# A change to a kernel

A Trainium2 kernel in Tile. Each change is traced through the code before it is run; then its result is given, and at the end why.

## The inputs

From the reference program:

~~~python
kernel_name = 'mk_adj_preln_d2_adj_512_5e125e'
~~~

The reference program's inputs, by name, type and shape:

~~~text
x: float32 [128, 128, 512]
adj: float32 [128, 128, 128]
L0_gnn_W1: float32 [1024, 512]
L0_gnn_b1: float32 [1024]
L0_gnn_gamma: float32 [1024]
L0_gnn_beta: float32 [1024]
L0_gnn_W2: float32 [512, 1024]
L0_gnn_b2: float32 [512]
L1_gnn_W: float32 [512, 1024]
~~~

## The kernel

This version passes the check below.

~~~python
from contextlib import ExitStack
import concourse.bass as bass
import concourse.tile as tile
from concourse import mybir
from concourse._compat import with_exitstack
FP = mybir.dt.float32
FR = mybir.dt.float32r
AF = mybir.ActivationFunctionType
ALU = mybir.AluOpType
AX = mybir.AxisListType
PSUM = bass.MemoryType.PSUM
DRAM = bass.MemoryType.DRAM
EPS_LN = 1e-5
EPS_DEG = 1e-6
TINY = 1.1754943508222875e-38
DOWN = 1.0 - 2.0**-13
ONE_UP = 1.0 + 2.0**-12
@with_exitstack
def gnn_kernel(
    ctx: ExitStack,
    tc: tile.TileContext,
    x: bass.AP,
    adj: bass.AP,
    w1t: bass.AP,
    b1: bass.AP,
    gamma: bass.AP,
    beta: bass.AP,
    w2t: bass.AP,
    b2: bass.AP,
    wt: bass.AP,
    out: bass.AP,
):
    nc = tc.nc
    N, C, D = x.shape
    DH = w1t.shape[1]
    P = 128
    B = 32
    Q = P // B
    KD, KH = D // P, DH // P
    assert C == P and D == 512 and DH == 2 * D
    ADD, SUB, MUL, MAX, AND = ALU.add, ALU.subtract, ALU.mult, ALU.max, ALU.bitwise_and
    copy = nc.scalar.activation
    HALVES = slice(0, 512), slice(512, 1024)
    const = ctx.enter_context(tc.tile_pool(name="const", bufs=1))
    left = ctx.enter_context(tc.tile_pool(name="left", bufs=1))
    pool = ctx.enter_context(tc.tile_pool(name="pool", bufs=1))
    dram = ctx.enter_context(tc.tile_pool(name="dram", bufs=3, space=DRAM))
    psum = ctx.enter_context(tc.tile_pool(name="psum", bufs=6, space=PSUM))
    def bank(name):
        return psum.tile([P, 512], FP, tag="w", name=name)
    def small_bank(name):
        return psum.tile([P, 512], FP, tag="n", name=name, bufs=2)
    b1_bc = const.tile([P, DH], FP, name="b1_bc")
    b2_bc = const.tile([P, D], FP, name="b2_bc")
    c0 = const.tile([P, D], FP, name="c0")
    gb = const.tile([P, 2, KH], FP, name="gb")
    eps = const.tile([P, 1], FP, name="eps")
    eps_root = const.tile([P, 1], FP, name="eps_root")
    nc.vector.memset(eps, EPS_LN)
    class Half:
        def __init__(self, name):
            self.name = name
            self.raw = const.tile([P, KD, 512], FP, tag=name + "d", name=name + "r")
            self.h, self.l = (const.tile([P, KD, 512], FP, tag=name + m, name=name + m).bitcast(FR)
                              for m in "hl")
            self.d = None
        def up(self, i, eng=nc.scalar):
            t = self.raw[:, 2 * i : 2 * i + 2]
            if eng is nc.scalar:
                copy(t, t, AF.Copy, scale=4096.0)
            else:
                eng.tensor_scalar(t, t, 4096.0, None, MUL)
        def high(self, i):
            c = slice(2 * i, 2 * i + 2)
            copy(self.h[:, c], self.raw[:, c], AF.Copy, scale=DOWN / 4096.0)
        def low(self, i):
            c = slice(2 * i, 2 * i + 2)
            nc.vector.scalar_tensor_tensor(self.l[:, c], self.h[:, c], -4096.0, self.raw[:, c], MUL, ADD)
        def rest(self, i, eng=nc.vector):
            if self.d is None:
                self.d = const.tile([P, KD, 512], FP, tag=self.name + "d", name=self.name + "d").bitcast(FR)
            c = slice(2 * i, 2 * i + 2)
            eng.tensor_tensor(self.d[:, c], self.l[:, c], self.h[:, c], SUB)
    w1, w2, w3 = ([Half(f"w{n}{i}") for i in range(2)] for n in (1, 2, 3))
    def load_w1(half, i):
        src = w1t.rearrange("(k p) h -> p k h", p=P)
        c = slice(2 * i, 2 * i + 2)
        nc.sync.dma_start(out=w1[half].raw[:, c], in_=src[:, c, HALVES[half]])
    def load_w2(half):
        src = w2t.rearrange("(j k a) o -> j a k o", j=Q, a=B)
        for j in range(Q):
            nc.sync.dma_start(out=w2[half].raw[B * j : B * (j + 1)],
                              in_=src[j, :, KD * half : KD * (half + 1)])
    def load_w3(half):
        src = wt.rearrange("(n j k a) o -> n j a k o", n=2, j=Q, a=B)
        for j in range(Q):
            nc.sync.dma_start(out=w3[half].raw[B * j : B * (j + 1)], in_=src[1 - half, j])
    def scale_w2(k, eng):
        t = w2[k // KD].raw[:, k % KD]
        if eng is nc.scalar:
            copy(t, t, AF.Copy, scale=vector_of(1, k))
        else:
            eng.tensor_scalar(t, t, vector_of(1, k), None, MUL)
    def load_bias(dst, src):
        nc.sync.dma_start(out=dst, in_=src.partition_broadcast(P))
    def load_affine():
        for j in range(Q):
            for i, v in enumerate((beta, gamma)):
                nc.gpsimd.dma_start(
                    out=gb[B * j : B * (j + 1), i].rearrange("a (l m) -> a l m", m=2),
                    in_=v.rearrange("(l a) (j m) -> j a l m", a=B, j=Q)[j])
        nc.gpsimd.tensor_scalar(gb[:, 1], gb[:, 1], 4096.0, None, MUL)
    def vector_of(i, k):
        c = 2 * (k % 4) + k // 4
        return gb[:, i, c : c + 1]
    BETA = []
    def beta_row(k):
        if not BETA:
            BETA.append(bank("pc"))
        nc.tensor.matmul(BETA[0], vector_of(0, k).to_broadcast([P, P]), w2[k // KD].raw[:, k % KD],
                         start=(k == 0), stop=(k == KH - 1))
    def beta_out():
        nc.vector.tensor_copy(c0, BETA[0])
    X, ADJ, ADJB, ANT = {}, {}, {}, {}
    def load_blocks(dst, src, queue=nc.sync):
        for j in range(Q):
            queue.dma_start(
                out=dst[B * j : B * (j + 1)].rearrange("b (i a) -> b i a", a=B),
                in_=src.rearrange("(i b) (j a) -> j b i a", b=B, a=B)[j],
            )
    def load_x(g):
        X[g] = pool.tile([P, D], FP, tag="x", name="x_t", bufs=6)
        nc.sync.dma_start(out=X[g], in_=x[g])
    def load_adj(g):
        ADJ[g] = pool.tile([P, P], FP, tag="adj", name="adj_t")
        nc.sync.dma_start(out=ADJ[g], in_=adj[g])
    def load_adjb(g, queue=nc.sync):
        ADJB[g] = pool.tile([P, P], FP, tag="adjb", name="adjb", bufs=2)
        load_blocks(ADJB[g], adj[g], queue)
    STATS = {}
    def sums(key, src, junk, width, func=AF.Identity):
        STATS[key] = t = pool.tile([P, 8], FP, tag=f"st{key[0]}", name="st", bufs=2)
        copy(junk, src, func, accum_out=t[:, 0:1])
        copy(t[:, 1:2], t[:, 0:1], AF.Copy, scale=-1.0 / width)
    def spread(key, src, junk, width):
        t = STATS[key]
        copy(junk, src, AF.Square, bias=t[:, 1:2], accum_out=t[:, 2:3])
        copy(t[:, 3:4], t[:, 2:3], AF.Sqrt, bias=eps, scale=1.0 / width)
    def scales(g, kind):
        t = STATS[kind, g]
        nc.vector.reciprocal(t[:, 4:5], t[:, 3:4])
        nc.vector.tensor_tensor(t[:, 5:6], t[:, 1:2], t[:, 4:5], MUL)
    def normalise(key, dst, src, func):
        t = STATS.pop(key)
        copy(dst, src, func, bias=t[:, 5:6], scale=t[:, 4:5])
    SB, HT, S, DN, H0, Z, PZ, SPLIT = ({} for _ in range(8))
    def mean_operator(g):
        a = ADJ.pop(g)
        deg = pool.tile([P, 1], FP, tag="deg", name="deg", bufs=2)
        nc.vector.tensor_reduce(deg, a, AX.X, ADD)
        nc.vector.tensor_scalar(deg, deg, EPS_DEG, 1.0 / 4096.0, MAX, MUL)
        nc.vector.reciprocal(deg, deg)
        nc.vector.tensor_scalar(a, a, deg, None, MUL)
        ADJ[g] = a
    def mean_out(g):
        ANT[g] = trip_out(ADJ.pop(g), "an")
    def mean_in(g):
        d = ANT[g]
        ANT[g] = pool.tile([P, P], FP, tag="anb", name="anb")
        load_blocks(ANT[g], d)
    def mean_transpose(g):
        anb = ANT[g]
        full = pool.tile([P, P], FP, tag="ant", name="ant")
        nc.vector.transpose(full, anb)
        parts = pool.tile([P, 3, P], FP, tag="anp", name="anp").bitcast(FR)
        ANT[g] = h, l, d = [parts[:, i] for i in range(3)]
        copy(h, full, AF.Copy, scale=DOWN / 4096.0)
        def rest():
            nc.vector.scalar_tensor_tensor(l, h, -4096.0, full, MUL, ADD)
            nc.vector.scalar_tensor_tensor(d, h, -4097.0, full, MUL, ADD)
        SPLIT["an", g] = rest
    def mean_rest(g):
        SPLIT.pop(("an", g))()
    def incidence(g):
        HT[g] = at = pool.tile([P, P], FP, tag="ht", name="adjt")
        nc.vector.transpose(at, ADJB.pop(g))
        SB[g] = sb = pool.tile([P, P + 1], FP, tag="sb", name="sb")
        nc.vector.tensor_copy(sb[:, P : P + 1], at[:, 0:1])
        nc.vector.tensor_scalar(at, at, 0.0, None, ALU.not_equal)
        cnt = pool.tile([P, 1], FP, tag="cnt", name="cnt", bufs=2)
        nc.vector.tensor_reduce(cnt, at, AX.X, ADD)
        nc.vector.tensor_scalar(cnt, cnt, 1.0, None, MAX)
        nc.vector.reciprocal(cnt, cnt)
        nc.vector.tensor_scalar(sb[:, :P], at, cnt, None, MUL)
    def node_matrix(g):
        ps = small_bank("ps_s")
        nc.tensor.matmul(ps[:, : P + 1], HT.pop(g), SB.pop(g), start=True, stop=True)
        s = pool.tile([P, P + 1], FP, tag="s", name="s", bufs=4)
        copy(s, ps[:, : P + 1], AF.Copy)
        S[g] = s[:, :P]
        DN[g] = s[:, P : P + 1]
    def node_scale(g):
        inv = pool.tile([P, 1], FP, tag="inv", name="inv", bufs=2)
        w = DN[g]
        nc.vector.tensor_scalar(inv, w, TINY, None, MAX)
        nc.vector.reciprocal(inv, inv)
        DN[g] = dn = pool.tile([P, 2], FP, tag="dinv", name="dinv", bufs=6)
        nc.vector.scalar_tensor_tensor(dn[:, 0:1], w, 0.0, inv, ALU.is_gt, MUL)
        nc.vector.tensor_scalar(dn[:, 1:2], dn[:, 0:1], ONE_UP, None, MUL)
    def x_sums(g, tag="B"):
        H0[g] = pool.tile([P, D], FP, tag=tag, name="h0")
        sums((1, g), X[g], H0[g], D)
        spread((1, g), X[g], H0[g], D)
    def x_norm(g):
        normalise((1, g), H0[g], X[g], AF.Relu)
    def residual(g, eng=nc.gpsimd):
        eng.tensor_tensor(X[g], X[g], H0[g], ADD)
        eng.tensor_tensor(X[g], X[g], b2_bc, ADD)
    def conv1_nodes(g):
        PZ[g] = z = small_bank("pz")
        for k in range(KD):
            nc.tensor.matmul(z[:, k * P : (k + 1) * P], H0[g][:, k * P : (k + 1) * P], S[g],
                             start=True, stop=True)
    def conv1_high(g, early=False):
        if early:
            z = [left.tile([P, KD, P], FP, tag=f"h{i}", name="z") for i in (1, 2, 3)]
        else:
            z = left.tile([P, 3, KD, P], FP, tag="z", name="z")
            z = [z[:, i] for i in range(3)]
        z = [v.bitcast(FR) for v in z]
        h, l, d = (v.rearrange("p k c -> p (k c)") for v in z)
        pz = PZ.pop(g)
        copy(h, pz, AF.Copy, scale=DOWN)
        Z[g] = [lambda k, v=v: v[:, k, :] for v in z]
        def low():
            nc.vector.tensor_tensor(l, pz, h, SUB)
        def rest():
            nc.vector.scalar_tensor_tensor(d, h, 2.0**-12, l, MUL, SUB)
        PZ[g] = low, rest
    def conv1_low(g):
        PZ[g][0]()
    def conv1_rest(g):
        PZ.pop(g)[1]()
    def product(left, halves, main, name):
        kk = KD * len(halves)
        def right(m, k):
            return getattr(halves[k // KD], "hld"[m])[:, k % KD, :]
        pm, pd = bank(name + "m"), bank(name + "d")
        for i in range(2):
            for k in range(kk):
                nc.tensor.matmul(pm, left[i](k), right(i, k), start=(i == 0 and k == 0),
                                 stop=(i == 1 and k == kk - 1))
        main(pm)
        for k in range(kk):
            nc.tensor.matmul(pd, left[2](k), right(2, k), start=(k == 0),
                             stop=(k == kk - 1), skip_group_check=True)
        return pd
    R, PR, NT, N_LEFT, G, PG, PY, H3, H3T, H_LEFT, GB, PB, OP = ({} for _ in range(13))
    def conv1_weights(g, half):
        PR[g, half] = product(Z[g], w1[half : half + 1], lambda pm: PY.update({(g, half): pm}), "r")
    def conv1_main(g, half):
        if half == 0:
            R[g] = pool.tile([P, DH], FP, tag="r", name="r")
        copy(R[g][:, HALVES[half]], PY.pop((g, half)), AF.Copy, scale=DN[g][:, 1:2])
    def conv1_out(g, half, eng=nc.gpsimd):
        cols = HALVES[half]
        r, dn = R[g][:, cols], DN[g]
        nc.vector.scalar_tensor_tensor(r, PR.pop((g, half)), dn[:, 0:1], r, MUL, ADD)
        eng.tensor_tensor(r, r, b1_bc[:, cols], ADD)
    def inner_sums(g):
        sums((2, g), R[g], R[g], DH, AF.Relu)
        spread((2, g), R[g], pool.tile([P, DH], mybir.dt.bfloat16, tag="junk", name="junk"), DH)
    def inner_norm(g):
        normalise((2, g), R[g], R[g], AF.Identity)
    def trip_out(src, name):
        d = dram.tile(list(src.shape), FP, tag=name + "d", name=name + "_scratch")
        nc.sync.dma_start(out=d, in_=src)
        return d
    def trip_in(d, tag, name):
        width = d.shape[1]
        t = (left if tag == "t2" else pool).tile([P, Q, width // P, B], FP, tag=tag, name=name + "b")
        for j in range(Q):
            nc.sync.dma_start(out=t[B * j : B * (j + 1)].rearrange("b i k a -> b i (k a)"),
                              in_=d.rearrange("(i b) (j e) -> j b i e", b=B, j=Q)[j])
        return t
    def turned(t, tag, name):
        nt = left.tile([P, t.shape[2], P], FP, tag=tag, name=name + "t")
        nc.vector.transpose(nt.rearrange("p k (i b) -> p k i b", b=B),
                            t.rearrange("p i k a -> p k i a"))
        return nt
    def inner_out(g):
        NT[g] = trip_out(R.pop(g), "n")
    def inner_in(g):
        NT[g] = trip_in(NT[g], "t2", "n")
    def split_high(key, a, tags):
        h, l, d = ([list(a.shape), FP, tag, key[0] + m] for tag, m in zip(tags, "hld"))
        def part(shape, dtype, tag, name):
            return left.tile(shape, dtype, tag=tag, name=name).bitcast(FR)
        h = part(*h)
        copy(h, a, AF.Copy, scale=DOWN)
        def low(eng=nc.gpsimd):
            SPLIT[key] = part(*l)
            eng.tensor_tensor(SPLIT[key], a, h, SUB)
        def rest():
            low = SPLIT.pop(key)
            t = part(*d)
            nc.vector.scalar_tensor_tensor(t, h, 2.0**-12, low, MUL, SUB)
            return [lambda k, v=v: v[:, k] for v in (h, low, t)] if len(a.shape) > 2 else (h, low, t)
        return low, rest
    def inner_turn(g):
        NT[g] = turned(NT[g], "t1", "n")
    def inner_high(g):
        NT[g] = split_high(("n", g), NT[g], ("t3", "t2", "t1"))
    def inner_low(g, *eng):
        NT[g][0](*eng)
    def inner_rest(g):
        N_LEFT[g] = NT.pop(g)[1]()
    def conv2_weights(g):
        PG[g] = product(N_LEFT.pop(g), w2, lambda pm: PY.update({g: pm}), "g")
    def conv2_main(g):
        G[g] = t = pool.tile([P, D], FP, tag="A", name="g")
        copy(t, PY.pop(g), AF.Copy, scale=ONE_UP)
    def conv2_weights_out(g):
        nc.vector.tensor_tensor(G[g], PG.pop(g), G[g], ADD)
    def conv2_bias(g, eng=nc.gpsimd):
        eng.tensor_tensor(G[g], G[g], c0, ADD)
    def conv2_nodes(g):
        PY[g] = py = small_bank("py")
        nc.tensor.matmul(py, S.pop(g), G.pop(g), start=True, stop=True)
    def conv2_out(g):
        nc.vector.scalar_tensor_tensor(X[g], PY.pop(g), DN.pop(g)[:, 0:1], X[g], MUL, ADD)
    def layer1_sums(g):
        H3[g] = pool.tile([P, D], FP, tag="A", name="h3")
        sums((3, g), X[g], H3[g], D)
    def layer1_spread(g):
        spread((3, g), X[g], H3[g], D)
    def layer1_norm(g):
        normalise((3, g), H3[g], X[g], AF.Relu)
    def layer1_trip_out(g):
        H3T[g] = trip_out(H3.pop(g), "h")
    def layer1_trip_in(g):
        H3T[g] = trip_in(H3T[g], "hbt", "h")
    def layer1_turn(g):
        H3T[g] = turned(H3T[g], "h1", "h")
    def layer1_high(g):
        H3T[g] = split_high(("h", g), H3T[g], ("h2", "h3", "h1"))
    def layer1_low(g):
        H3T[g][0](nc.vector)
    def layer1_rest(g):
        H_LEFT[g] = H3T.pop(g)[1]()
    def layer1_mean(g):
        GB[g] = t = pool.tile([P, D], FP, tag="junk", name="gb_t")
        PB[g] = product(H_LEFT[g], w3[:1],
                        lambda pm: copy(t, pm, AF.Copy, scale=ONE_UP), "b")
    def layer1_mean_out(g):
        nc.vector.tensor_tensor(GB[g], PB.pop(g), GB[g], ADD)
    def layer1_mean_high(g):
        GB[g] = split_high(("b", g), GB[g], ("h2", "h3", "h1"))
    def layer1_mean_low(g):
        GB[g][0]()
    def layer1_mean_rest(g):
        GB[g] = GB[g][1]()
    def layer1_self(g):
        OP[g] = product(H_LEFT.pop(g), w3[1:], lambda pm: PB.update({g: pm}), "a")
    def layer1_self_main(g):
        o = pool.tile([P, D], FP, tag="hbt", name="o")
        copy(o, PB.pop(g), AF.Copy, scale=ONE_UP)
        OP[g] = o, OP[g]
    def aggregate(g):
        for i, (left, right) in enumerate(zip(ANT.pop(g), GB.pop(g))):
            nc.tensor.matmul(OP[g] if i == 2 else PB[g], left, right, start=False, stop=i > 0,
                             skip_group_check=True)
    def finish(g):
        o, pd = OP.pop(g)
        nc.vector.tensor_tensor(o, pd, o, ADD)
        nc.vector.scalar_tensor_tensor(o, o, 0.0, X.pop(g), MAX, ADD)
        nc.sync.dma_start(out=out[g], in_=o)
    def step(s, extra={}, done=()):
        def do(f, g, *a):
            if 0 <= g < N and f not in done:
                f(g, *a)
            for x in extra.get(f.__name__ + "".join(map(str, a)), ()):
                x()
        do(mean_in, s - 3)
        do(load_adj, s - 2)
        do(layer1_turn, s - 3)
        do(layer1_self_main, s - 4)
        do(layer1_high, s - 3)
        do(conv2_bias, s - 2)
        do(layer1_low, s - 3)
        do(layer1_rest, s - 3)
        do(finish, s - 4)
        do(load_x, s + 2)
        do(conv1_weights, s, 0)
        do(conv1_main, s, 0)
        do(conv1_out, s, 0)
        do(conv1_weights, s, 1)
        do(conv1_main, s, 1)
        do(node_matrix, s + 1)
        do(conv1_out, s, 1)
        do(conv2_nodes, s - 2)
        do(conv2_out, s - 2)
        do(conv1_nodes, s + 1)
        do(conv1_high, s + 1)
        do(inner_turn, s - 1)
        do(layer1_sums, s - 2)
        do(inner_high, s - 1)
        do(inner_low, s - 1)
        do(layer1_spread, s - 2)
        do(scales, s - 2, 3)
        do(conv1_low, s + 1)
        do(node_scale, s + 1)
        do(conv1_rest, s + 1)
        do(x_sums, s + 2)
        do(layer1_norm, s - 2)
        do(layer1_trip_out, s - 2)
        do(scales, s + 2, 1)
        do(layer1_mean, s - 3)
        do(layer1_mean_out, s - 3)
        do(layer1_mean_high, s - 3)
        do(layer1_mean_low, s - 3)
        do(x_norm, s + 2)
        do(residual, s + 2)
        do(mean_transpose, s - 3)
        do(layer1_self, s - 3)
        do(inner_sums, s)
        do(inner_rest, s - 1)
        do(layer1_trip_in, s - 2)
        do(mean_rest, s - 3)
        do(layer1_mean_rest, s - 3)
        do(scales, s, 2)
        do(incidence, s + 2)
        do(mean_operator, s - 2)
        do(mean_out, s - 2)
        do(inner_norm, s)
        do(inner_out, s)
        do(conv2_weights, s - 1)
        do(aggregate, s - 3)
        do(load_adjb, s + 4)
        do(inner_in, s)
        do(conv2_main, s - 1)
        do(conv2_weights_out, s - 1)
    def head():
        copy(eps_root, eps, AF.Sqrt)
        load_x(0)
        load_adjb(0, nc.scalar)
        for half in range(2):
            for i in range(2):
                load_w1(half, i)
        load_affine()
        load_x(1)
        load_adjb(1)
        load_bias(b1_bc, b1)
        for half in range(2):
            load_w2(half)
        load_bias(b2_bc, b2)
        load_x(2)
        load_adjb(2)
        load_adj(0)
        x_sums(0)
        w1[0].up(0)
        w1[0].high(0)
        scales(0, 1)
        x_norm(0)
        w1[0].up(1)
        w1[0].high(1)
        incidence(0)
        w1[0].low(0)
        node_matrix(0)
        node_scale(0)
        conv1_nodes(0)
        w1[0].low(1)
        w1[1].up(0)
        w1[1].high(0)
        w1[0].rest(0)
        conv1_high(0)
        conv1_low(0)
        conv1_rest(0)
        w1[0].rest(1)
        w1[1].up(1)
        w1[1].high(1)
        w1[1].low(0)
        x_sums(1, "A")
        scales(1, 1)
        w1[1].low(1)
        incidence(1)
        x_norm(1)
        conv1_weights(0, 0)
        conv1_main(0, 0)
        for k in range(2):
            beta_row(k)
            scale_w2(k, nc.scalar)
        w1[1].rest(0)
        w1[1].rest(1)
        node_matrix(1)
        node_scale(1)
        conv1_nodes(1)
        conv1_weights(0, 1)
        conv1_high(1, True)
        conv1_low(1)
        conv1_rest(1)
        conv1_main(0, 1)
        for k in range(2, 4):
            beta_row(k)
        conv1_weights(1, 0)
        conv1_out(0, 0, nc.vector)
        for k in range(2, 4):
            scale_w2(k, nc.vector)
        for i in range(2):
            w2[0].high(i)
        conv1_out(0, 1, nc.vector)
        load_adjb(3)
        load_w3(0)
        load_w3(1)
        for k in range(4, 8):
            beta_row(k)
        conv1_weights(1, 1)
        inner_sums(0)
        w2[0].low(0)
        w2[0].low(1)
        residual(0)
        for k in range(4, 6):
            scale_w2(k, nc.vector)
        scales(0, 2)
        inner_norm(0)
        inner_out(0)
        for k in range(6, 8):
            scale_w2(k, nc.vector)
        incidence(2)
        x_sums(2)
        scales(2, 1)
        w2[1].high(0)
        w2[1].low(0)
        x_norm(2)
        node_matrix(2)
        node_scale(2)
        conv1_nodes(2)
        w2[1].high(1)
        w2[1].low(1)
        conv1_high(2)
        conv1_low(2)
        conv1_rest(2)
        conv1_main(1, 0)
        conv1_main(1, 1)
        beta_out()
        inner_in(0)
        load_x(3)
        load_adjb(4)
        load_x(4)
        load_adjb(5)
        inner_turn(0)
        inner_high(0)
        w3[0].up(0)
        w3[0].high(0)
        conv1_out(1, 0, nc.vector)
        inner_low(0, nc.vector)
        conv1_out(1, 1, nc.vector)
        conv1_weights(2, 0)
        conv1_weights(2, 1)
        for i in range(2):
            w2[0].rest(i)
        residual(1)
        inner_sums(1)
        w2[1].rest(0)
        scales(1, 2)
        inner_norm(1)
        inner_out(1)
        w3[0].up(1)
        w3[0].high(1)
        w2[1].rest(1)
        inner_rest(0)
        conv2_weights(0)
        residual(2)
        incidence(3)
        x_sums(3)
        scales(3, 1)
        x_norm(3)
        node_matrix(3)
        node_scale(3)
        conv1_nodes(3)
        conv2_main(0)
        conv2_weights_out(0)
        conv2_bias(0, nc.vector)
        conv2_nodes(0)
        conv1_high(3, True)
        conv1_main(2, 0)
        conv1_main(2, 1)
        conv1_low(3)
        conv1_rest(3)
        conv1_weights(3, 0)
        conv1_weights(3, 1)
        inner_in(1)
        conv2_out(0)
        conv1_out(2, 0, nc.vector)
        layer1_sums(0)
        layer1_spread(0)
        inner_turn(1)
        conv1_out(2, 1, nc.vector)
        inner_high(1)
        scales(0, 3)
        inner_low(1, nc.vector)
        layer1_norm(0)
        layer1_trip_out(0)
        w3[0].low(0)
        w3[1].up(0)
        w3[1].high(0)
        inner_rest(1)
        conv2_weights(1)
        inner_sums(2)
        w3[0].low(1)
        scales(2, 2)
        conv2_main(1)
        inner_norm(2)
        conv2_weights_out(1)
        conv2_bias(1, nc.vector)
        conv2_nodes(1)
        conv2_out(1)
        inner_out(2)
        layer1_trip_in(0)
        mean_operator(0)
        mean_out(0)
        w3[1].low(0)
        w3[1].up(1)
        w3[1].high(1)
        w3[1].low(1)
        residual(3)
        incidence(4)
        layer1_turn(0)
        layer1_high(0)
        layer1_low(0)
        layer1_rest(0)
        w3[0].rest(0)
        w3[0].rest(1)
        inner_in(2)
        w3[1].rest(0)
        w3[1].rest(1)
        load_adjb(6)
        x_sums(4)
        scales(4, 1)
        x_norm(4)
        residual(4)
    with tc.manual_schedule():
        head()
        step(3, done=(conv1_weights, conv2_bias, conv2_nodes, conv2_out,
                      layer1_turn, layer1_high, layer1_low, layer1_rest))
        for s in range(4, N + 4):
            step(s)
_OUT = ((128, 128, 512), "float32")
def kernel(x, adj, L0_gnn_W1, L0_gnn_b1, L0_gnn_gamma, L0_gnn_beta, L0_gnn_W2, L0_gnn_b2, L1_gnn_W):
    import numpy as np
    import concourse.bacc as bacc
    from concourse.bass_utils import run_bass_kernel_spmd
    given = {
        "x": np.asarray(x),
        "adj": np.asarray(adj),
        "w1t": np.asarray(L0_gnn_W1).T,
        "b1": np.asarray(L0_gnn_b1),
        "gamma": np.asarray(L0_gnn_gamma).reshape(-1, 128).T,
        "beta": np.asarray(L0_gnn_beta).reshape(-1, 128).T,
        "w2t": np.asarray(L0_gnn_W2).T,
        "b2": np.asarray(L0_gnn_b2),
        "wt": np.asarray(L1_gnn_W).T,
    }
    nc = bacc.Bacc("TRN2", target_bir_lowering=False, num_devices=1)
    arrays, args = {}, []
    for name, a in given.items():
        a = np.ascontiguousarray(a)
        arrays[f"in_{name}_dram"] = a
        args.append(nc.dram_tensor(f"in_{name}_dram", a.shape, mybir.dt.from_np(a.dtype), kind="ExternalInput").ap())
    shape, dtype = _OUT
    args.append(nc.dram_tensor("out_dram", shape, mybir.dt.from_np(np.dtype(dtype)), kind="ExternalOutput").ap())
    with tile.TileContext(nc) as tc:
        gnn_kernel(tc, *args)
    r = run_bass_kernel_spmd(nc, [arrays], core_ids=[0])
    return r.results[0]["out_dram"]
~~~

## The check

Each version is built for the chip and then run in the instruction-level simulator with its race detector on. The run must end, and the outputs must be finite and agree with the reference within bounds. A version can fail by a data race, a semaphore race, a deadlock, NaN or inf, wrong values, a read of memory that it has not written, or a refusal by the build. The simulator fills memory that was never written with NaN and refuses most reads of bytes that still belong to an earlier tile. Tile gives a tile its slot at its first write; tiles of one tag take their slots in the order in which the code first writes them, while other ready work may be reordered; a deadlock over slots is found when the kernel is built.

## Change 1, to the kernel above

~~~diff
--- before.py
+++ after.py
@@ -349,7 +349,7 @@
     def layer1_rest(g):
         H_LEFT[g] = H3T.pop(g)[1]()
     def layer1_mean(g):
-        GB[g] = t = pool.tile([P, D], FP, tag="junk", name="gb_t")
+        GB[g] = t = pool.tile([P, D], FP, tag="hbt", name="gb_t")
         PB[g] = product(H_LEFT[g], w3[:1],
                         lambda pm: copy(t, pm, AF.Copy, scale=ONE_UP), "b")
     def layer1_mean_out(g):
@@ -363,7 +363,7 @@
     def layer1_self(g):
         OP[g] = product(H_LEFT.pop(g), w3[1:], lambda pm: PB.update({g: pm}), "a")
     def layer1_self_main(g):
-        o = pool.tile([P, D], FP, tag="hbt", name="o")
+        o = pool.tile([P, D], FP, tag="junk", name="o")
         copy(o, PB.pop(g), AF.Copy, scale=ONE_UP)
         OP[g] = o, OP[g]
     def aggregate(g):
@@ -381,8 +381,6 @@
                 f(g, *a)
             for x in extra.get(f.__name__ + "".join(map(str, a)), ()):
                 x()
-        do(mean_in, s - 3)
-        do(load_adj, s - 2)
         do(layer1_turn, s - 3)
         do(layer1_self_main, s - 4)
         do(layer1_high, s - 3)
@@ -391,6 +389,7 @@
         do(layer1_rest, s - 3)
         do(finish, s - 4)
         do(load_x, s + 2)
+        do(load_adj, s - 2)
         do(conv1_weights, s, 0)
         do(conv1_main, s, 0)
         do(conv1_out, s, 0)
@@ -406,34 +405,35 @@
         do(layer1_sums, s - 2)
         do(inner_high, s - 1)
         do(inner_low, s - 1)
+        do(mean_operator, s - 3)
+        do(mean_out, s - 3)
+        do(mean_in, s - 3)
+        do(layer1_mean, s - 3)
         do(layer1_spread, s - 2)
+        do(conv1_low, s + 1)
+        do(conv1_rest, s + 1)
         do(scales, s - 2, 3)
-        do(conv1_low, s + 1)
-        do(node_scale, s + 1)
-        do(conv1_rest, s + 1)
-        do(x_sums, s + 2)
+        do(inner_sums, s)
+        do(layer1_mean_out, s - 3)
         do(layer1_norm, s - 2)
         do(layer1_trip_out, s - 2)
-        do(scales, s + 2, 1)
-        do(layer1_mean, s - 3)
-        do(layer1_mean_out, s - 3)
         do(layer1_mean_high, s - 3)
         do(layer1_mean_low, s - 3)
+        do(inner_rest, s - 1)
+        do(node_scale, s + 1)
+        do(scales, s, 2)
+        do(mean_transpose, s - 3)
+        do(inner_norm, s)
+        do(inner_out, s)
+        do(layer1_trip_in, s - 2)
+        do(mean_rest, s - 3)
+        do(x_sums, s + 2)
+        do(layer1_mean_rest, s - 3)
+        do(incidence, s + 2)
+        do(scales, s + 2, 1)
         do(x_norm, s + 2)
         do(residual, s + 2)
-        do(mean_transpose, s - 3)
         do(layer1_self, s - 3)
-        do(inner_sums, s)
-        do(inner_rest, s - 1)
-        do(layer1_trip_in, s - 2)
-        do(mean_rest, s - 3)
-        do(layer1_mean_rest, s - 3)
-        do(scales, s, 2)
-        do(incidence, s + 2)
-        do(mean_operator, s - 2)
-        do(mean_out, s - 2)
-        do(inner_norm, s)
-        do(inner_out, s)
         do(conv2_weights, s - 1)
         do(aggregate, s - 3)
         do(load_adjb, s + 4)
@@ -617,8 +617,6 @@
         conv2_out(1)
         inner_out(2)
         layer1_trip_in(0)
-        mean_operator(0)
-        mean_out(0)
         w3[1].low(0)
         w3[1].up(1)
         w3[1].high(1)
~~~

### Trace

1. Hunks in order.
 - `layer1_mean`: `gb_t` moves from tag `junk` to `hbt` (pool `pool`, bufs 1, 2048 B per partition).
 - `layer1_self_main`: `o` moves from `hbt` to `junk`, same size.
 - Top of `step`: `mean_in(s-3)` and `load_adj(s-2)` are removed.
 - `load_adj(s-2)` returns after `load_x(s+2)`, touching tag `adj`.
 - Middle of `step`: `mean_operator` and `mean_out` now take `s-3` instead of `s-2`, with `mean_in` and `layer1_mean` right after them. The statistics, norm, incidence and trip calls change places.
 - `head`: `mean_operator(0)` and `mean_out(0)` are removed.

2. Tag `hbt`. In step s, `layer1_turn(s-3)` reads the trip tile on VectorE. `layer1_mean(s-3)` then writes `gb_t` from ScalarE, `layer1_mean_out` updates it, and `layer1_mean_high` and `layer1_mean_low` read it. Only then does `layer1_trip_in(s-2)` write the next tile. In step 3 the first tile comes from head's `layer1_trip_in(0)`, read by head's `layer1_turn(0)`. At s=60 the owners are 57, 57, 58. Each owner's last reader comes earlier in the code than the next owner's first write, so this closes.

3. Tag `junk`. `layer1_self_main(s-4)` writes `o`; `finish(s-4)` reads it and starts `nc.sync.dma_start(out=out[g], in_=o)`. The later `inner_sums(s)` writes the bf16 junk of 1024*2 = 2048 B and is its only user. The output DMA is already issued by then. `o` of the next step follows. Closed, and no space grows.

4. Does `layer1_mean_high` block for ever on tag `h2`, which `H_LEFT` still occupies? Its ScalarE write waits for the PE reads of `layer1_self(s-3)`. Between `layer1_mean` and `layer1_self` the PE has no other work, and `layer1_self` needs only `H_LEFT`, `w3` and two `w` banks. Those banks come from conv1 groups whose `conv1_main` and `conv1_out` precede. None needs a ScalarE instruction behind the blocked copy. Closed.

5. Tag `adj`: `ADJ[g] = pool.tile([P, P], FP, tag="adj", name="adj_t")` gives no bufs, so the pool's bufs=1 holds: one slot. Head calls `load_adj(0)`, which fills it. The head no longer uses that tile, since `mean_operator(0)` and `mean_out(0)` are gone.

6. Step 3 by hand. `load_adj(s - 2)` is `load_adj(1)`, a `nc.sync.dma_start` whose destination needs the single `adj` slot. Tile 0 still has its accessors ahead: `mean_operator(0)` on VectorE, then `mean_out(0)`, which calls `trip_out(ADJ.pop(g), "an")` and there `nc.sync.dma_start(out=d, in_=src)`. The `done` tuple of step 3 lists neither, so both run with g=0.

7. Could the wait for slot 0 be met anyway, as for `load_adjb(2)` in head, which needs a third tile of a two-slot tag before `incidence(0)`? There the only reader of tile 0 is a VectorE transpose, and `adjb` 0 was loaded on `nc.scalar`, so no later sync instruction is needed. Here the last reader of `adj` 0 is itself a sync DMA. The sync queue holds `load_adj(1)` first, waiting for release of tile 0, and `mean_out(0)` behind it. The Trainium skill's DMA page says semaphore waits of a DMA are carried out on the issuing sequencer before dispatch, so the blocked load keeps the queue from reaching `mean_out(0)`. The cycle is: load 1 -> release of tile 0 -> `mean_out(0)` -> sync queue order -> load 1.

8. Could the order be changed to avoid it? All calls stand inside `with tc.manual_schedule():`, which by its name keeps the written order per engine; its body is not printed. In the former code `mean_out(s-2)` ended step s and `load_adj` opened step s+1, so the single slot was free by order. The same cycle appears in a middle step: at s=60, `load_adj(58)` precedes `mean_out(57)`. At s=130 `load_adj(128)` is skipped by `0 <= g < N`, which is too late to help.

9. Remaining places. The dictionary is sound: `ADJ[1]` is set while `ADJ[0]` is popped under its own key, so no Python error hides the cycle. `mean_out`, `mean_in`, `mean_transpose`, `mean_rest`, `aggregate` are in dependency order for g=s-3. `inner_sums(s)` follows `conv1_out(s,1)`; `scales(s,2)` precedes `inner_norm(s)`. `node_scale(s+1)` precedes its use in the next step's `conv1_main`. `incidence(s+2)` still precedes `load_adjb(s+4)`. `x_norm(s+2)` follows `scales(s+2,1)`. No further fault.

10. Weighing: the tag swap is sound. The delay of `mean_operator` and `mean_out` by one step leaves two `adj` tiles alive over one slot, with the releasing DMA behind the waiting one on the same queue. This does not depend on timing, and is met at the second `adj` tile. The forecast is a slot deadlock found when the kernel is built; the only reserve is a scheduler that would move the load.

Verdict before the run: it deadlocks (chance of passing: 4 in 100).

### Result

The version deadlocked.

~~~text
DeadlockException: Deadlock detected!
Tile adj_t_717 (needed by I-718, InstDMACopy from kernel.py::136) is waiting for a slot of tag 'adj' of pool 'pool' (bufs=1); all of that tag's slots are held by adj_t_141.
If the tiles on a line above must be live at the same time, raise bufs= for their tag or give some of them another tag.
  line 670, in kernel: with tile.TileContext(nc) as tc:
~~~

## Trying a fix

Steps 5 to 7 hold: `adj_t_717` is likely `adj` tile 1, I-718 its load, `adj_t_141` head's tile 0, still held with bufs=1. The load must follow `mean_out(s-3)` on the sync queue; a second slot would cost 512 B per partition.

~~~diff
--- before.py
+++ after.py
@@ -390,5 +390,4 @@
         do(finish, s - 4)
         do(load_x, s + 2)
-        do(load_adj, s - 2)
         do(conv1_weights, s, 0)
         do(conv1_main, s, 0)
@@ -409,4 +408,5 @@
         do(mean_out, s - 3)
         do(mean_in, s - 3)
+        do(load_adj, s - 2)
         do(layer1_mean, s - 3)
         do(layer1_spread, s - 2)
~~~

The load now follows the only releasing DMA, and the next step's `mean_operator` reads it. No tile grows; a count gives about 212832 B of about 208 KiB per partition, so a second slot would not fit. The remaining risk is a hidden deadlock over `h2`, where `layer1_mean_high` waits for `layer1_self`. PE has no intervening work there and its banks are free, so a pass is likely. Chance of passing: 88 in 100.

The patched version passed the check.

The pass confirms that the moved load closes the slot cycle and that no second fault was hidden; the patched version was not run on a chip. The patch cures the fault. It gives up the early place of the load beside `load_x(s + 2)`. With one slot, the next `adj` load could not overlap the previous graph's `mean_operator` and `mean_out` from there either. That a second slot would not fit rests on the skill's approximate 208 KiB and was not run. No other printed place needs the same mend.

## Why change 1 failed

A tile waits at its first write while all slots of its tag are held, and under `manual_schedule` a reader queued behind that waiting write cannot release the slot. The tag rule stands in the message, the rest in bufs=1 and the order of the calls, which `manual_schedule` keeps per engine. Before the change, `mean_out(s - 2)` stood in the step before the next `load_adj`, so one slot sufficed.

On a chip. The build stops while the instructions are being ordered, so no program exists and nothing reaches a chip.

The trace in hindsight. The forecast was right, and by the reported cause. Steps 5 to 7 decided it. One detail of step 8 is loose: in the former code `conv2_weights`, `inner_norm`, `inner_out` and others still followed `mean_out(s - 2)` in step s, and `mean_in` stood before `load_adj` at the top of step s+1; the order of reader before load, on which the step rests, is as it says. Recounted, these numbers hold: g=1 against g=0 at s=3, 58 against 57 at s=60, the 2048 B junk tile, and the skip at s=130. Step 8 took the meaning of `manual_schedule` from its name; the result agrees that no reordering rescued the load. The pass of the patched version, which keeps the swap of `hbt` and `junk`, agrees with steps 2 to 4.

To carry over. When a change delays the last reader of a tile past the first write of a later tile that needs its slot, or moves that write ahead of the reader, check that nothing needed to release the slot stands behind the waiting write on its queue or needs the data it writes. A reader that comes later in the code is harmless where neither holds, as with `load_adjb(2)` before `incidence(0)` in `head`. Two DMAs on one queue, as here, close the cycle. Check also the first tile left over from the prologue.
